# A change to a kernel

A Trainium2 kernel in raw Bass. Each change is traced through the code before it is run; then its result is given, and at the end why.

## The inputs

From the reference program:

~~~python
kernel_name = 'mk_early_fusion_d2_tok_img256_r4_ecc6dc'
~~~

The reference program's inputs, by name, type and shape:

~~~text
x: float32 [8, 1, 1024, 64]
txt: float32 [8, 32, 64]
L0_tok_d_gamma_batched: float32 [1024, 1024]
L0_tok_Wq: float32 [64, 64]
L0_tok_bq: float32 [64]
L0_tok_Wk: float32 [64, 64]
L0_tok_bk: float32 [64]
L0_tok_Wv: float32 [64, 64]
L0_tok_bv: float32 [64]
L0_tok_Wo: float32 [64, 64]
L0_tok_bo: float32 [64]
L0_tok_prelu_a: float32 []
L0_attn_qkv_w: float32 [64, 192]
L0_attn_qkv_b: float32 [192]
L0_attn_proj_w: float32 [64, 64]
L0_attn_proj_b: float32 [64]
L0_attn_rpb_table: float32 [127, 8]
L0_ffn_gate_w: float32 [64, 16]
L0_ffn_gate_b: float32 [16]
L0_ffn_w1: float32 [16, 64, 128]
L0_ffn_b1: float32 [16, 128]
L0_ffn_w2: float32 [16, 128, 64]
L0_ffn_b2: float32 [16, 64]
L0_ffn_gamma: float32 [64]
L0_ffn_beta: float32 [64]
L1_attn_Wq: float32 [64, 64]
L1_attn_Wkv: float32 [128, 64]
L1_attn_Wproj: float32 [64, 64]
L1_attn_bproj: float32 [64]
L1_ffn_ln1_w: float32 [64]
L1_ffn_ln2_w: float32 [64]
L1_ffn_wq: float32 [64, 64]
L1_ffn_wk: float32 [32, 64]
L1_ffn_wv: float32 [32, 64]
L1_ffn_wo: float32 [64, 64]
L1_ffn_router_w: float32 [8, 64]
L1_ffn_w1: float32 [8, 170, 64]
L1_ffn_w2: float32 [8, 64, 170]
L1_ffn_w3: float32 [8, 170, 64]
~~~

## The kernel

This version passes the check below. Parts that the changes do not touch are left out, as marked.

~~~python
from contextlib import ExitStack
import numpy as np
import concourse.bass as bass
from concourse import mybir
F32 = mybir.dt.float32
BF16 = mybir.dt.bfloat16
U32 = mybir.dt.uint32
ALU = mybir.AluOpType
ACT = mybir.ActivationFunctionType
AX = mybir.AxisListType
P = 128
B = 8
# ... lines 13 to 15 left out
C = 64
NT = 9
# ... lines 18 to 26 left out
    def sb(self, name, shape, dt=F32):
        return self.ctx.enter_context(self.nc.sbuf_tensor(f"{self.stage}_{name}", shape, dt))
# ... lines 29 to 46 left out
        nm = Names(nc, ctx, "cst")
# ... lines 48 to 58 left out
def at_least(eng, sem, value):
    if not isinstance(value, int) or value > 0:
        eng.wait_ge(sem, value)
def by_two(eng, step):
    step(0, 0, True, False)
    for it in range(0, (B - 2) // 2):
# ... lines 65 to 68 left out
    for it in range(0, (B - 2) // 2):
# ... lines 70 to 75 left out
def token_mix(nc, a, const, ps, h_out):
# ... lines 77 to 82 left out
    with ExitStack() as ctx:
        nm = Names(nc, ctx, "mix")
# ... lines 85 to 117 left out
        names = ("w_in", "gam_in", "gt_mm", "gt_cp", "wv_mm", "wv_cp", "wa_made", "wr_made", "wb_made", "wc_made",
                 "hi_made", "rest_made", "mid_made", "low_made", "xt_mm", "xt_cp", "qk_mm", "qhi_made", "qrest_made",
                 "qmid_made", "stacks_made", "v_mm", "v_made", "s_mm", "g_made", "pv_mm", "y_cp", "neg_made", "y_act",
                 "yt_mm", "res_made", "stored", "txt_out")
        S = dict(zip(names, nm.sems(*names)))
# ... lines 123 to 172 left out
        def _(pool):
            def front(b, par):
                pool.wait_ge(S["hi_made"], b + 1)
                pool.tensor_tensor(xrest[:, :, :], x[:, par, :, :], xs[:, :, 0, :], ALU.subtract).then_inc(S["rest_made"], 1)
                pool.wait_ge(S["mid_made"], b + 1)
                pool.tensor_tensor(xs[:, :, 2, :], xrest[:, :, :], xs[:, :, 1, :], ALU.subtract).then_inc(S["low_made"], 1)
# ... lines 179 to 181 left out
        def _(pe):
# ... lines 183 to 219 left out
            def scores(b, par, n, last):
# ... lines 221 to 231 left out
                mm.then_inc(S["s_mm"], 1)
            def weigh(b, par, i):
# ... lines 234 to 240 left out
                mm.then_inc(S["pv_mm"], 1)
# ... lines 242 to 267 left out
        def _(act):
            def front(b, par):
# ... lines 270 to 279 left out
                at_least(act, S["s_mm"], (b - 1) * NS)
# ... lines 281 to 294 left out
            def end(b, par):
                act.wait_ge(S["pv_mm"], (b + 1) * nt)
# ... lines 297 to 322 left out
        def _(dve):
            def rest(i):
                def part(b, par):
                    dve.wait_ge(S["qhi_made"], b * 4 + i + 1)
                    src = hi2[:, i, :] if i < 2 else kA[:, par, (i % 2) * BANK:(i % 2 + 1) * BANK]
                    dve.scalar_tensor_tensor(rest2[:, i, :], ps[:, QK_BANK[i], :], bqk[:, i // 2:i // 2 + 1], src, ALU.add,
                                             ALU.subtract).then_inc(S["qrest_made"], 1)
                return part
            def stack(i):
                def part(b, par):
                    cols = slice((i % 2) * BANK, (i % 2 + 1) * BANK)
                    dve.wait_ge(S["qmid_made"], b * 4 + i + 1)
                    if i < 2:
# ... lines 336 to 338 left out
                        dve.tensor_tensor(q2[0:C, par, cols], rest2[0:C, i, :], mid2[0:C, i, :], ALU.subtract)\
                            .then_inc(S["stacks_made"], 1)
                    else:
                        dve.tensor_copy(kC[0:C, par, cols], kA[0:C, par, cols])
                        dve.tensor_tensor(kC[C:P, par, cols], rest2[C:P, i, :], kB[C:P, par, cols], ALU.subtract)\
# ... lines 344 to 349 left out
            def activate(b, par):
                dve.wait_ge(S["y_cp"], b + 1)
                dve.tensor_scalar(neg[:, :], y[:, :], 0.0, slope[:, 0:1], ALU.min, ALU.mult).then_inc(S["neg_made"], 1)
# ... lines 353 to 358 left out
            def step(b, par, first, last):
                for n in range(NS):
                    dve.wait_ge(S["s_mm"], b * NS + n + 1)
                    at_least(dve, S["pv_mm"], b * nt + n // 2 - 1)
                    dve.tensor_tensor(g[:, n % 4, :], ps[:, n % 2, :], gamT[:, n // 2, (n % 2) * BANK:(n % 2 + 1) * BANK],
                                      ALU.mult).then_inc(S["g_made"], 1)
# ... lines 365 to 368 left out
            dve.tensor_tensor(wr[:, :], wf[:, :], wA[:, :], ALU.subtract).then_inc(S["wr_made"], 1)
            dve.wait_ge(S["wb_made"], 1)
            dve.tensor_tensor(wC[C:P, :], wr[C:P, :], wB[C:P, :], ALU.subtract).then_inc(S["wc_made"], 1)
# ... lines 372 to 385 left out
def heads_prep(nc, a, const, ps, h_in, qt_d, kt_d, qs_d, v_d, vt_d):
    H, D = 8, 8
    R = 64
    with ExitStack() as ctx:
        nm = Names(nc, ctx, "pre")
# ... lines 391 to 399 left out
        qs = nm.sb("qs", [P, NT, H * R], BF16)
# ... lines 401 to 408 left out
        (w_in, w_scaled, zeroed, ones_set, t_in, t_split, consts_set, st_made, agg_made, var_made, root_made,
         rstd_made, xn_made, xt_mm, xt_cp, qkv_mm, hi_made, rest_made, qmid_made, kmid_made, low_made, qt_mm, qt_cp, kt_cp,
         tail_cp, vt_made, q_out, k_out, vt_out, qs_out) = nm.sems(
            "w_in", "w_scaled", "zeroed", "ones_set", "t_in", "t_split", "consts_set", "st_made", "agg_made",
# ... lines 413 to 427 left out
        def _(sp):
            sp.dma_start(w[0:C, :], a["L0_attn_qkv_w"]).then_inc(w_in, 16)
            sp.dma_start(w[C:C + 1, :], a["L0_attn_qkv_b"].rearrange("(o c) -> o c", o=1)).then_inc(w_in, 16)
            sp.dma_start(t126[:, :], a["L0_attn_rpb_table"][126:127, :].broadcast_to([P, H])).then_inc(t_in, 16)
# ... lines 432 to 437 left out
            def step(b, par, ahead):
# ... lines 439 to 448 left out
                sp.dma_start(qs_d[bass.ds(b, 1)].rearrange("b p n -> (b p) n"), qs[:, :, :].rearrange("p t n -> p (t n)"))\
# ... lines 450 to 466 left out
        def _(pool):
            pool.memset(h[:, :, FULL, :], 0.0).then_inc(zeroed, 1)
            pool.memset(qs[:, :, :], 0.0).then_inc(zeroed, 1)
# ... lines 470 to 473 left out
            qh = qs[:, :, :].rearrange("p t (h r) -> p t h r", r=R)
# ... lines 475 to 478 left out
            for b in range(0, B):
                for m in range(NB):
# ... lines 481 to 484 left out
                    pool.tensor_copy(parts(qs, m, 3, 2), src.unsqueeze(2).broadcast_to([P, n * H, 2, D]))\
                        .then_inc(qmid_made, 1)
        @block.tensor
        def _(pe):
# ... lines 489 to 501 left out
            def step(b, par, first, last):
# ... lines 503 to 513 left out
                for c in range(9):
# ... lines 515 to 519 left out
                    if c < 8:
                        src, u = (ks if c % 2 else qs), c // 2
# ... lines 522 to 524 left out
                    else:
                        apart(pe, const)
                        for s, src in enumerate((qs, ks)):
# ... lines 528 to 535 left out
        def _(act):
# ... lines 537 to 546 left out
            def step(b, par, first, last):
# ... lines 548 to 553 left out
                for m in range(NB):
                    n = tiles(m)
                    act.wait_ge(qkv_mm, b * NB + m + 1)
                    for j in range(n):
                        for s, (x, slot0, step) in enumerate(((qs, 0, 1), (ks, 1, 2))):
# ... lines 559 to 586 left out
        def _(dve):
# ... lines 588 to 593 left out
            dve.tensor_scalar(w[:, 0:C], w[:, 0:C], float(D) ** -0.5, None, ALU.mult).then_inc(w_scaled, 1)
            dve.wait_ge(t_in, 16)
# ... lines 596 to 598 left out
            for i in range(3):
# ... lines 600 to 602 left out
                if i < 2:
                    dve.tensor_tensor(t126r[:, i, :], src, kh[:, 0, :, 3 + i], ALU.subtract).then_inc(t_split, 1)
                    dve.wait_ge(t_split, i + 1)
                    src = t126r[:, i, :]
            def norm(b, par):
# ... lines 608 to 620 left out
                for t in range(NT):
                    dve.tensor_scalar(xn[:, t, :], h[:, par, t, :], stats[:, t, 0:1], rstd[:, t:t + 1], ALU.subtract,
                                      ALU.mult).then_inc(xn_made, 1)
            def low(b, m):
                n = tiles(m)
                for s, (x, got, slot, has) in enumerate(((qs, 5, 5, 3), (ks, 0, 0, 2))):
                    dve.wait_ge((qmid_made, kmid_made)[s], b * NB + m + 1)
                    dve.tensor_tensor(parts(x, m, slot, 1)[:, :, 0, :],
                                      rest[:, m, s, 0:n * C].rearrange("p (a d) -> p a d", d=D),
                                      parts(x, m, has, 1)[:, :, 0, :], ALU.subtract).then_inc(low_made, 1)
            def step(b, par, first, last):
                if not last:
                    norm(b + 1, 1 - par)
                for m in range(NB):
# ... lines 635 to 638 left out
                    for s, (x, has) in enumerate(((qs, 0), (ks, 1))):
                        at_least(dve, low_made, (b - 1) * 2 * NB + 2 * m + s + 1)
                        got = ps[:, 3 + m, 0:n * 3 * C].rearrange("p (t c) -> p t c", c=3 * C)[:, :, s * C:(s + 1) * C]
                        dve.tensor_tensor(rest[:, m, s, 0:n * C].rearrange("p (t h d) -> p t h d", t=n, d=D),
                                          got.rearrange("p t (h d) -> p t h d", d=D),
                                          parts(x, m, has, 1)[:, :, 0, :].rearrange("p (t h) d -> p t h d", t=n),
                                          ALU.subtract).then_inc(rest_made, 1)
# ... lines 646 to 677 left out
def attend(nc, a, const, ps, stage, causal, qt_d, kt_d, v_d, vt_d, o_d, corner=None):
    U = 4
    PPB = kt_d.shape[1]
    pairs = B * PPB
# ... lines 682 to 686 left out
    NG, NC, NM = len(groups), sum(len(g) for _, g in groups), len(maxes)
# ... lines 688 to 693 left out
    with ExitStack() as ctx:
        nm = Names(nc, ctx, stage)
# ... lines 696 to 704 left out
        mrow = nm.sb("mrow", [P, NT, 2])
        mrest = nm.sb("mrest", [P, 2, NT, 2])
# ... lines 707 to 714 left out
        (set_up, mpart_set, ms_set, t_in, cor_rest, cor_hi, mask_set, s_mm, p_made, pv_mm, o_cp, mx_mm, mx_red, m_row, m_hi, m_r1,
         m_mid, c_made, t_mm, t_cp) = nm.sems(
            "set_up", "mpart_set", "ms_set", "t_in", "cor_rest", "cor_hi", "mask_set", "s_mm", "p_made", "pv_mm", "o_cp", "mx_mm", "mx_red", "m_row",
            "m_hi", "m_r1", "m_mid", "c_made", "t_mm", "t_cp")
# ... lines 719 to 721 left out
        IT = pairs // U
        NL = 16 * (4 if causal else 5)
        QT = 3
        AHEAD = 3 * round(NM * 0.28 / 3)
        BETWEEN = AHEAD // 3
        assert (NM + QT) % MRING == 0 and AHEAD - BETWEEN >= MRING
        side = ([("max", 1, m) for m in range(AHEAD, NM)] + [("max", 2, m) for m in range(BETWEEN)]
                + [("turn", 1, w) for w in range(QT)] + [("max", 2, m) for m in range(BETWEEN, AHEAD)])
# ... lines 730 to 736 left out
        def ms_rows(col):
            w = P if causal else C
            return ms[:, :, :].rearrange("p t (s r) -> p t s r", r=w)[:, :, :, col]
# ... lines 740 to 744 left out
        def _(sp):
            if not causal:
                sp.dma_start(t126[:, :], a["L0_attn_rpb_table"][126:127, :].broadcast_to([P, 8])).then_inc(t_in, 16)
                sp.dma_start(craw[:, :, :], corner).then_inc(t_in, 16)
# ... lines 749 to 758 left out
            if not causal:
                sp.wait_ge(set_up, 1)
            for u in range(U):
                load(0, u)
            for it in range(1, IT):
                for u in range(U):
                    sp.wait_ge(pv_mm, (it * U + u + 1 - U) * NG)
                    load(it, u)
        @block.gpsimd
        def _(pool):
            if causal:
                pool.memset(mask_kq[:, :], 0.0).then_inc(set_up, 1)
                pool.memset(mask_qk[:, :], 0.0).then_inc(set_up, 1)
                pool.wait_ge(set_up, 2)
# ... lines 773 to 776 left out
            else:
                pool.memset(qT[:, :, :, :], 0.0).then_inc(set_up, 1)
            def step(it):
                for u in range(U):
                    pool.wait_ge(o_cp, (it * U + u + 1) * 3)
# ... lines 782 to 789 left out
            for x in stored:
                pool.wait_ge(x, 16 * 2 * pairs)
        @block.tensor
        def _(pe):
            pe.wait_ge(mask_set if causal else cor_hi, 2 if causal else 3)
            eye = const["eye16"]
            def ring_free(pos, k, last):
# ... lines 797 to 800 left out
                elif last:
                    pe.wait_ge(mx_red, min(pair * NM + n + 1, pairs * NM))
                else:
                    pe.wait_ge(mx_red, pair * NM + n + 1)
            def max_scores(m, u, slot):
# ... lines 806 to 819 left out
                mm.then_inc(mx_mm, 1)
# ... lines 821 to 831 left out
            def side_step(it, u, pos, last):
# ... lines 833 to 838 left out
                if kind == "turn" and n == 0:
                    pe.wait_ge(c_made, k + ahead + 1)
# ... lines 841 to 848 left out
            for m in range(AHEAD):
                if m >= MRING:
                    pe.wait_ge(mx_red, m - MRING + 1)
# ... lines 852 to 854 left out
            def scores(it, u, g, last):
                t, chunks = groups[g]
                for c, (s, i, off) in enumerate(chunks):
                    n = u * NC + first_chunk[g] + c
                    pe.wait_ge(p_made, it * U * NC + n - 3 if n >= 4 else it * U * NC)
# ... lines 860 to 878 left out
                    mm.then_inc(s_mm, 1)
                    for pos in range(cut[first_chunk[g] + c], cut[first_chunk[g] + c + 1]):
                        side_step(it, u, pos, last)
            def values(it, u, g):
                t, chunks = groups[g]
                n0 = u * NC + first_chunk[g]
                if g == 0 or third_last[t - 1] == g - 1:
                    pe.wait_ge(o_cp, (it * U + u) * 3 + t)
                for c, (s, i, off) in enumerate(chunks):
                    pe.wait_ge(p_made, it * U * NC + n0 + c + 1)
# ... lines 889 to 899 left out
                mm.then_inc(pv_mm, 1)
# ... lines 901 to 914 left out
        def _(act):
# ... lines 916 to 931 left out
            def step(it, last):
                def out_third(u, t):
                    act.wait_ge(pv_mm, (it * U + u) * NG + third_last[t] + 1)
                    if t == 0:
                        act.wait_ge(stored[u % 2], (it * (U // 2) + u // 2) * 64)
                    act.activation(o[:, u % 2, t * TH:(t + 1) * TH], ps[:, 7, 0:TH], ACT.Identity).then_inc(o_cp, 1)
                pending = None
                for u in range(U):
                    for g, (t, chunks) in enumerate(groups):
                        for c, (s, i, off) in enumerate(chunks):
                            n = u * NC + first_chunk[g] + c
                            act.wait_ge(s_mm, it * U * NC + n + 1)
                            if n >= RING:
                                old = n - RING
                                act.wait_ge(pv_mm, it * U * NG + (old // NC) * NG + group_of[old % NC] + 1)
                            else:
                                act.wait_ge(pv_mm, it * U * NG)
                            kn = P if s is not None else 64
                            act.activation(p[0:kn, n % RING, off:TH], ps[0:kn, n % 4, off:TH], ACT.Exp)\
                                .then_inc(p_made, 1)
# ... lines 952 to 963 left out
            body(act, step)
        @block.vector
        def _(dve):
            dve.memset(mpart[:, :, :, :], -3e38).then_inc(mpart_set, 1)
            dve.memset(ms[:, :, :], 0.0).then_inc(ms_set, 1)
            dve.wait_ge(ms_set, 1)
            if not causal:
                for col in range(3, 6):
                    dve.memset(ms_rows(col), 1.0)
            if not causal:
                dve.wait_ge(t_in, 32)
                dve.tensor_tensor(cdel[:, 0, :].rearrange("p (m h) -> p m h", h=8), craw[:, :, :],
                                  t126[:, :].unsqueeze(1).broadcast_to([P, 160, 8]), ALU.subtract).then_inc(cor_rest, 1)
                for x in range(3):
                    dve.wait_ge(cor_rest, x + 1)
                    src = cdel[:, x, :].rearrange("p (m h) -> p h m", h=8)
                    dve.tensor_copy(cor[:, :, x, :], src).then_inc(cor_hi, 1)
                    if x < 2:
                        dve.wait_ge(cor_hi, x + 1)
                        dve.tensor_tensor(cdel[:, x + 1, :].rearrange("p (m h) -> p h m", h=8), src, cor[:, :, x, :],
                                          ALU.subtract).then_inc(cor_rest, 1)
            dve.wait_ge(mpart_set, 1)
            def make(k, u):
                for m, (s, j, i, k0, w) in enumerate(maxes):
                    place = (m - AHEAD if m >= AHEAD else side.index(("max", 2, m))) % MRING
                    dve.wait_ge(mx_mm, k * NM + m + 1)
                    n = rows(j)
                    dve.tensor_reduce(mpart[0:n, j, s, i:i + 1], ps[0:n, 4 + place, 0:w], AX.X, ALU.max)\
                        .then_inc(mx_red, 1)
                dve.wait_ge(mx_red, (k + 1) * NM)
                dve.tensor_reduce(mrow[:, :, :], mpart[:, :, :, :], AX.X, ALU.max).then_inc(m_row, 1)
                dve.wait_ge(m_row, k + 1)
                src = mrow
                at_least(dve, t_mm, k * QT)
                dve.tensor_scalar(ms_rows(RM), src[:, :, :], -1.0, None, ALU.mult).then_inc(m_hi, 1)
                dve.wait_ge(m_hi, k + 1)
                dve.scalar_tensor_tensor(mrest[:, 0, :, :], src[:, :, :], -1.0, ms_rows(RM), ALU.mult, ALU.subtract)\
                    .then_inc(m_r1, 1)
                dve.wait_ge(m_r1, k + 1)
                dve.tensor_copy(ms_rows(RM + 1), mrest[:, 0, :, :]).then_inc(m_mid, 1)
                dve.wait_ge(m_mid, k + 1)
                dve.tensor_tensor(ms_rows(RM + 2), mrest[:, 0, :, :], ms_rows(RM + 1), ALU.subtract)\
                    .then_inc(c_made, 1)
            def step(it, last):
                for u in range(U - 1 if last else U):
                    make(it * U + u + 1, (u + 1) % U)
            make(0, 0)
            body(dve, step)
def attend_heads(nc, a, const, ps, qt_d, kt_d, qs_d, v_d, vt_d, o_d, corner):
    stage = "att"
    U, PPB = 4, 4
    pairs = B * PPB
    IT = pairs // U
    D = 8
    DV = D + 1
    QT, MRING, PRING = 2, 3, 4
    units = [(t, i) for t in range(3) for i in (*range(FULL), None)]
    groups = [(t, [(t, i) for i in part]) for t in range(3) for part in ((0, 1), (2, 3), (4, 5), (6, 7), (None,))]
    NU, NG = len(units), len(groups)
    first_unit = [sum(len(g) for _, g in groups[:n]) for n in range(NG)]
    group_of = [n for n, (_, g) in enumerate(groups) for _ in g]
    third_last = [5 * t + 4 for t in range(3)]
# ... lines 1026 to 1032 stand in the diff
    place = [(m - AHEAD if m >= AHEAD else side.index(("max", 2, m))) % MRING for m in range(NM)]
    cut = [len(side) * c // NU for c in range(NU + 1)]
    with ExitStack() as ctx:
        nm = Names(nc, ctx, stage)
        qT = nm.sb("qT", [P, U, N], BF16)
        qm = nm.sb("qm", [P, 2, N], BF16)
        qs = nm.sb("qs", [P, U, NT, P], BF16)
        kT = nm.sb("kT", [P, U, N], BF16)
        kz = nm.sb("kz", [P, U, 2 * TT], BF16)
        qz = nm.sb("qz", [P, U, 2 * TT], BF16)
        v = nm.sb("v", [P, U, NT, 2, 32])
        vt = nm.sb("vt", [64, U, 2, 32])
        p = nm.sb("p", [P, PRING, 2, TH])
        o = nm.sb("o", [P, 2, N])
# ... lines 1047 to 1059 stand in the diff
        block = ctx.enter_context(nc.Block())
        NL = 16 * 9
        def half(s):
            return slice(s * C, (s + 1) * C)
        def body(eng, step):
            for it in range(0, IT - 1):
                step(it, False)
            step(IT - 1, True)
        @block.sync
        def _(sp):
            sp.dma_start(t126[:, :], a["L0_attn_rpb_table"][126:127, :].broadcast_to([P, 8])).then_inc(t_in, 16)
            sp.dma_start(craw[:, :, :], corner).then_inc(t_in, 16)
            def load(it, u):
                bi = bass.ds(it, 1)
                for dst, src in ((kT[:, u, :], kt_d[bi, u].rearrange("b p n -> (b p) n")),
                                 (qT[:, u, :], qt_d[bi, u].rearrange("b p n -> (b p) n")),
                                 (qs[:, u, :, :], qs_d[bi].rearrange("b p (t n) -> (b p) t n", t=NT)[:, :, u * P:(u + 1) * P]),
                                 (v[:, u, :, :, :], v_d[bi, u].rearrange("b p (t s d) -> (b p) t s d", t=NT, s=2)),
                                 (vt[:, u, :, :], vt_d[bi].rearrange("b p (h d) -> (b p) h d", d=32)[:, 2 * u:2 * u + 2, :])):
                    sp.dma_start(dst, src).then_inc(loads[u], 16)
                for x, d in ((kz, kt_d), (qz, qt_d)):
                    for s in range(2):
                        sp.dma_start(x[half(s), u, s * TT:(s + 1) * TT], d[bi, u, half(s), TX:N].rearrange("b p n -> (b p) n"))\
                            .then_inc(loads[u], 16)
            sp.wait_ge(set_up, 2)
            for u in range(U):
                load(0, u)
            for it in range(1, IT):
                for u in range(U):
                    sp.wait_ge(pv_mm, (it * U + u + 1 - U) * NG)
                    load(it, u)
        @block.gpsimd
# ... lines 1092 to 1105 stand in the diff
                pool.wait_ge(x, 16 * 2 * pairs)
        @block.tensor
        def _(pe):
            pe.wait_ge(cor_hi, 3)
            eye = const["eye16"]
            def ring_free(pos, k, last):
                kind, ahead, n = side[pos - MRING]
                pair = k + ahead - (pos < MRING)
                if kind == "turn":
                    pe.wait_ge(t_cp, pair * QT + n + 1)
                elif last:
                    pe.wait_ge(mx_red, min(pair * NM + n + 1, pairs * NM))
                else:
                    pe.wait_ge(mx_red, pair * NM + n + 1)
                apart(pe, const)
            def max_scores(m, u):
                kind, s, j, c = maxes[m]
                bank = 4 + place[m]
                if kind == "full":
                    near = j == 0 and c == 1
                    mm = pe.matmul(ps[:, bank, :], qT[half(s), u, j * P:(j + 1) * P], kT[half(s), u, c * BANK:(c + 1) * BANK],
                                   start=True, stop=not near)
                    if near:
                        for x in range(3):
                            mm = pe.matmul(ps[:, bank, 384:512], eye[:, :], cor[:, 2 * u + s, x, 0:P], start=False, stop=x == 2)
                elif kind == "keys":
                    for t in range(FULL):
                        out = ps[:, bank, t * TT:(t + 1) * TT]
                        mm = pe.matmul(out, qT[half(s), u, t * P:(t + 1) * P], kT[half(s), u, TX:N], start=True, stop=t > 0)
                        if t == 0:
                            for x in range(3):
                                mm = pe.matmul(out, eye[:, :], cor[:, 2 * u + s, x, P:160], start=False, stop=x == 2)
                else:
                    mm = pe.matmul(ps[0:2 * TT, bank, 0:TH], qz[:, u, :], kT[:, u, c * TH:(c + 1) * TH], start=True, stop=True)
                mm.then_inc(mx_mm, 1)
            def turn(w, u, pos):
                bank = ps[:, 4 + pos % MRING, :].bitcast(BF16)
                if w == 0:
                    for t in range(FULL):
                        mm = pe.transpose(bank[:, t * P:(t + 1) * P], qs[:, u, t, :], eye[:, :])
                else:
                    mm = pe.transpose(bank[:, 0:2 * TT], qs[0:2 * TT, u, FULL, :], eye[0:2 * TT, 0:2 * TT])
                mm.then_inc(t_mm, 1)
            def side_step(it, u, pos, last):
                kind, ahead, n = side[pos]
                if last and u + ahead >= U:
                    return
                k, slot = it * U + u, (u + ahead) % U
                if kind == "max" and n == 0:
                    pe.wait_ge(loads[slot], (it + (u + ahead) // U + 1) * NL)
                if kind == "turn" and n == 0:
                    pe.wait_ge(c_made, k + ahead + 1)
                ring_free(pos, k, last)
                if kind == "max":
                    max_scores(n, slot)
                else:
                    turn(n, slot, pos)
            pe.wait_ge(loads[0], NL)
            for m in range(AHEAD):
                if m > 0:
                    pe.wait_ge(mx_red, m)
                max_scores(m, 0)
            for pos in range(len(side)):
                side_step(-1, U - 1, pos, False)
            def scores(it, u, g, last):
                t, parts = groups[g]
                cols = slice(t * TH, (t + 1) * TH)
                for c, (_, i) in enumerate(parts):
                    n = u * NU + first_unit[g] + c
                    pe.wait_ge(p_made, it * U * NU + n - 1 if n >= 2 else it * U * NU)
# ... lines 1176 to 1190 left out
                    mm.then_inc(s_mm, 1)
                    for pos in range(cut[first_unit[g] + c], cut[first_unit[g] + c + 1]):
                        side_step(it, u, pos, last)
            def values(it, u, g):
                t, parts = groups[g]
                n0 = u * NU + first_unit[g]
                if g % 5 == 0:
                    pe.wait_ge(o_cp, (it * U + u) * 3 + t)
                for c, (_, i) in enumerate(parts):
                    pe.wait_ge(p_made, it * U * NU + n0 + c + 1)
# ... lines 1201 to 1209 left out
                            mm = pe.matmul(ps[32 * cg:32 * cg + 32, 7, 0:TH], v[:, u, i, s, :], p[:, r, s, :], start=i < 2,
                                           stop=i == FULL - 1)
                mm.then_inc(pv_mm, 1)
            def step(it, last):
                for u in range(U):
                    for g in range(NG):
                        if u == 0 and g == 0:
                            pe.wait_ge(t_cp, (it * U + 1) * QT)
                            scores(it, 0, 0, last)
                        if g + 1 < NG:
                            scores(it, u, g + 1, last)
                        elif u + 1 < U:
                            pe.wait_ge(t_cp, (it * U + u + 2) * QT)
                            scores(it, u + 1, 0, last)
                        values(it, u, g)
            body(pe, step)
        @block.scalar
        def _(act):
            def turned(k, u, w):
                bank = ps[:, 4 + side.index(("turn", 1, w)) % MRING, :].bitcast(BF16)
                act.wait_ge(t_mm, k * QT + w + 1)
                if w == 0:
                    cp = act.activation(qm[:, u % 2, 0:TX], bank[:, :], ACT.Identity)
                else:
                    for s in range(2):
                        cp = act.activation(qm[half(s), u % 2, TX:N], bank[half(s), s * TT:(s + 1) * TT], ACT.Identity)
                cp.then_inc(t_cp, 1)
            def step(it, last):
                def out_third(u, t):
                    act.wait_ge(pv_mm, (it * U + u) * NG + third_last[t] + 1)
                    if t == 0:
                        act.wait_ge(stored[u % 2], (it * (U // 2) + u // 2) * 64)
                    act.activation(o[:, u % 2, t * TH:(t + 1) * TH], ps[:, 7, 0:TH], ACT.Identity).then_inc(o_cp, 1)
                pending = None
                for u in range(U):
                    for g, (t, parts) in enumerate(groups):
                        for c, (_, i) in enumerate(parts):
                            n = u * NU + first_unit[g] + c
                            act.wait_ge(s_mm, it * U * NU + n + 1)
                            if n >= PRING:
                                old = n - PRING
                                act.wait_ge(pv_mm, it * U * NG + (old // NU) * NG + group_of[old % NU] + 1)
                            else:
                                act.wait_ge(pv_mm, it * U * NG)
                            bank = 2 * (n % 2)
                            if i is None:
                                e = act.activation(p[0:2 * TT, n % PRING, 0, :], ps[0:2 * TT, bank, 0:TH], ACT.Exp)
                            else:
                                e = act.activation(p[:, n % PRING, :, :], ps[:, bank:bank + 2, 0:TH], ACT.Exp)
                            e.then_inc(p_made, 1)
                            if not (last and u == U - 1):
                                for w in range(QT):
                                    if cut[n % NU] <= side.index(("turn", 1, w)) < cut[n % NU + 1]:
                                        turned(it * U + u + 1, (u + 1) % U, w)
                        if pending is not None:
                            out_third(*pending)
                            pending = None
                        if g == third_last[t]:
                            pending = (u, t)
                out_third(*pending)
            for w in range(QT):
                turned(0, 0, w)
# ... lines 1272 to 1278 stand in the diff
            for x in range(3):
                dve.wait_ge(cor_rest, x + 1)
                src = cdel[:, x, :].rearrange("p (m h) -> p h m", h=8)
                dve.tensor_copy(cor[:, :, x, :], src).then_inc(cor_hi, 1)
                if x < 2:
# ... lines 1284 to 1295 stand in the diff
                    elif kind == "keys":
                        red = dve.tensor_reduce(mpart[:, 0:FULL, s, 2],
                                                ps[:, bank, 0:FULL * TT].rearrange("p (t n) -> p t n", n=TT), AX.X, ALU.max)
                    else:
# ... lines 1300 to 1317 stand in the diff
            make(0, 0)
            body(dve, step)
def project(nc, a, const, ps, stage, heads, D, o_d, w_in_d, bias_d, res_d, h_out, least=None):
    NO = o_d.shape[1]
    DV = D + 1
    HR = heads * DV
    with ExitStack() as ctx:
        nm = Names(nc, ctx, stage)
        o = nm.sb("o", [HR, 2, NO, N])
        den = nm.sb("den", [P, NT, heads])
        osum = nm.sb("osum", [HR, 2, N])
        rden = nm.sb("rden", [P, NT, heads])
        att = nm.sb("att", [P, NT, C])
        arest = nm.sb("arest", [P, NT, C])
        xs = nm.sb("xs", [P, 2, NT, 4, C], BF16)
        x1 = nm.sb("x1", [P, NPAD], BF16)
        x2 = nm.sb("x2", [P, NPAD], BF16)
        wf = nm.sb("wf", [P, C])
        wr = nm.sb("wr", [P, C])
        wA = nm.sb("wA", [P, C], BF16)
        wB = nm.sb("wB", [P, C], BF16)
        wC = nm.sb("wC", [P, C], BF16)
        bias = nm.sb("bias", [P, C])
        res = nm.sb("res", [P, 2, NT, C])
        resb = nm.sb("resb", [P, NT, C])
        hn = nm.sb("hn", [P, NT, C])
        names = ("w_in", "wa_made", "wr_made", "wb_made", "wc_made", "tail_set", "sum_made", "ot_mm", "den_made",
                 "rden_made", "att_made", "hi_made", "rest_made", "mid_made", "low_made", "xt_mm", "xt_cp", "resb_made",
                 "y_mm", "hn_made", "stored")
        S = dict(zip(names, nm.sems(*names)))
        o_in = nm.sems("o_in0", "o_in1")
        res_in = nm.sems("res_in0", "res_in1")
        tail_in = nm.sems("tail_in0", "tail_in1")
        block = ctx.enter_context(nc.Block())
        SPAN = [(0, 7), (7, 8), (8, 9)]
        res_b = res_d.rearrange("(b n) c -> b n c", n=N)
        out_b = h_out.rearrange("(b n) c -> b n c", n=N)
        NW = 16 * (3 if bias_d is not None else 2)
        @block.sync
        def _(sp):
            for r in (0, C):
                sp.dma_start(wf[r:r + C, :], w_in_d).then_inc(S["w_in"], 16)
            if bias_d is not None:
                sp.dma_start(bias[:, :], bias_d.rearrange("(o c) -> o c", o=1).broadcast_to([P, C])).then_inc(S["w_in"], 16)
            sp.wait_ge(S["tail_set"], 3)
            def load(b, par):
                at_least(sp, S["sum_made"], b - 1)
                sp.dma_start(o[:, par, :, :], o_d[bass.ds(b, 1)].rearrange("b e r n -> r (b e) n")).then_inc(o_in[par], 16)
            def load_rows(b, par):
                bi = bass.ds(b, 1)
                at_least(sp, S["hn_made"], (b - 1) * 2)
                sp.dma_start(res[:, par, 0:FULL, :], res_b[bi, 0:TX, :].rearrange("b (t p) c -> p (b t) c", p=P)).then_inc(res_in[par], 16)
                sp.dma_start(res[0:TT, par, FULL, :], res_b[bi, TX:N, :].rearrange("b n c -> (b n) c")).then_inc(tail_in[par], 16)
            def store(b):
                bi = bass.ds(b, 1)
                sp.wait_ge(S["hn_made"], b * 2 + 2)
                sp.dma_start(out_b[bi, 0:TX, :].rearrange("b (t p) c -> p (b t) c", p=P), hn[:, 0:FULL, :]).then_inc(S["stored"], 16)
                sp.dma_start(out_b[bi, TX:N, :].rearrange("b n c -> (b n) c"), hn[0:TT, FULL, :]).then_inc(S["stored"], 16)
            for b in range(2):
                load(b, b)
                load_rows(b, b)
            load(2, 0)
# ... lines 1380 to 1392 left out
        def _(pool):
# ... lines 1394 to 1396 left out
            def rest(b, par):
                pool.wait_ge(S["hi_made"], b + 1)
                at_least(pool, S["low_made"], b)
                pool.tensor_tensor(arest[:, :, :], att[:, :, :], xs[:, par, :, 0, :], ALU.subtract).then_inc(S["rest_made"], 1)
            def low(b, par):
                pool.wait_ge(S["mid_made"], b + 1)
                pool.tensor_tensor(xs[:, par, :, 2, :], arest[:, :, :], xs[:, par, :, 1, :], ALU.subtract).then_inc(S["low_made"], 1)
# ... lines 1404 to 1492 left out
        def _(dve):
# ... lines 1494 to 1500 left out
            def front(b, par):
# ... lines 1502 to 1512 left out
                for i, (t0, t1) in enumerate(SPAN):
# ... lines 1514 to 1516 left out
                    dve.tensor_tensor(att[0:n, t0:t1, :].rearrange("p t (h d) -> p (t h) d", d=D), got[:, :, 0:D],
                                      rden[0:n, t0:t1, :].rearrange("p t h -> p (t h)").unsqueeze(2)
                                      .broadcast_to([n, (t1 - t0) * heads, D]), ALU.mult).then_inc(S["att_made"], 1)
# ... lines 1520 to 1539 left out
            dve.tensor_tensor(wr[:, :], wf[:, :], wA[:, :], ALU.subtract).then_inc(S["wr_made"], 1)
            dve.wait_ge(S["wb_made"], 1)
            dve.tensor_tensor(wC[C:P, :], wr[C:P, :], wB[C:P, :], ALU.subtract).then_inc(S["wc_made"], 1)
# ... lines 1543 to 1551 left out
def moe(nc, a, const, ps, stage, relu, E, h_in, outer, h_out, gate_w, gate_b, norm_w, w1_d, b1_d, w3_d, w2_d, b2_d,
# ... lines 1553 to 1558 left out
    U = 2
# ... lines 1560 to 1569 left out
    with ExitStack() as ctx:
        nm = Names(nc, ctx, stage)
# ... lines 1572 to 1628 left out
        S = dict(zip(names, nm.sems(*names)))
# ... lines 1630 to 1706 left out
        def _(pool):
# ... lines 1708 to 1719 left out
            def scale(j, par):
                pool.wait_ge(S["ln_made"], j + 1)
                pool.tensor_tensor(ln[:, 1, :, :], ln[:, 0, :, :], gb[:, 0, :].unsqueeze(1).broadcast_to([P, MT, C]),
                                   ALU.mult).then_inc(S["gamma_made"], 1)
# ... lines 1724 to 1887 left out
        def _(dve):
            def made(j, name):
                dve.wait_ge(S[name], j + 1)
            def norm_stats(j, par):
# ... lines 1892 to 1896 left out
                else:
                    dve.tensor_tensor(cen[:, :, :], h[:, par, :, :], h[:, par, :, :], ALU.mult).then_inc(S["st_made"], 1)
# ... lines 1899 to 1901 left out
                    dve.tensor_scalar(var[:, :], stats[:, :, 0], 1.0 / C, RMS_EPS, ALU.mult, ALU.add)\
                        .then_inc(S["var_made"], 1)
            def aggregate(j, par):
# ... lines 1905 to 1911 left out
                dve.tensor_tensor(cen[:, :, :], h[:, par, :, :], stats[:, :, 0:1].broadcast_to([P, MT, C]), ALU.subtract)\
                    .then_inc(S["cen_made"], 1)
            def norm(j, par):
# ... lines 1915 to 1918 left out
                if relu:
                    made(j, "cen_made")
                    dve.tensor_tensor(xn[:, par, :, :], cen[:, :, :], scale, ALU.mult).then_inc(S["xn_made"], 1)
                else:
                    dve.tensor_tensor(cen[:, :, :], h[:, par, :, :], scale, ALU.mult).then_inc(S["cen_made"], 1)
                    made(j, "cen_made")
                    dve.tensor_tensor(xn[:, par, :, :], cen[:, :, :], nw[:, :].unsqueeze(1).broadcast_to([P, MT, C]),
                                      ALU.mult).then_inc(S["xn_made"], 1)
# ... lines 1927 to 1939 left out
            def gap_(j, par):
                made(j, "max_made")
                dve.tensor_tensor(gap[:, :, :], lg[:, :, :], m8[:, :, 0:1].broadcast_to([P, MT, E]), ALU.subtract)\
# ... lines 1943 to 1954 left out
            def pick(j, par):
# ... lines 1956 to 1964 left out
                if relu:
                    done(dve.tensor_tensor(top[:, :, :], mask[:, :, :], ex[:, :, :], ALU.mult))
                else:
                    done(dve.tensor_reduce(tot[:, 0, :], ex[:, :, :], AX.X, ALU.add))
                    done(dve.reciprocal(tot[:, 1, :], tot[:, 0, :]))
                    done(dve.tensor_tensor(prob[:, :, :], ex[:, :, :], tot[:, 1, :].unsqueeze(2).broadcast_to([P, MT, E]),
                                           ALU.mult))
                    done(dve.tensor_tensor(top[:, :, :], mask[:, :, :], prob[:, :, :], ALU.mult))
            def share(j, par):
# ... lines 1974 to 1978 left out
                done(dve.tensor_tensor(wt[:, :, :], top[:, :, :], tot[:, 4, :].unsqueeze(2).broadcast_to([P, MT, E]),
                                       ALU.mult))
            def parts(j, par):
# ... lines 1982 to 1985 left out
                done(dve.tensor_tensor(wrest[:, :, :], wt[:, :, :], stk[:, :, 0:E], ALU.subtract))
                dve.tensor_copy(stk[:, :, E:2 * E], wrest[:, :, :]).then_inc(S["stk_made"], 1)
                dve.wait_ge(S["stk_made"], j * 3 + 2)
                dve.tensor_tensor(stk[:, :, 2 * E:E3], wrest[:, :, :], stk[:, :, E:2 * E], ALU.subtract)\
# ... lines 1990 to 2004 left out
            def moments(j, par):
# ... lines 2006 to 2012 left out
                dve.tensor_tensor(cen2[:, :, :], y1[:, :, :], stats2[:, :, 0:1].broadcast_to([P, MT, C]), ALU.subtract)\
                    .then_inc(S["end_made"], 1)
            def end_norm(j, par):
# ... lines 2016 to 2019 left out
                dve.tensor_tensor(ln[:, 0, :, :], cen2[:, :, :], rstd2[:, :].unsqueeze(2).broadcast_to([P, MT, C]), ALU.mult)\
# ... lines 2021 to 2030 left out
            def step(k, par, first, last):
                for n in range(NH):
# ... lines 2033 to 2036 left out
                    if not relu:
                        dve.tensor_tensor(sw[0:m, r, :, :], act1[0:m, r, :, :], ps[0:m, WB:WB + 2, 0:EN], ALU.mult)\
# ... lines 2039 to 2043 left out
                    dve.tensor_tensor(g[0:m, r, :, :], src[0:m, r, :, :], ps[0:m, bank:bank + 2, 0:EN], ALU.mult)\
# ... lines 2045 to 2052 left out
            if relu:
                dve.wait_ge(S["rows_in"], NROWS)
                for x in range(3):
# ... lines 2056 to 2059 left out
                    if x < 2:
                        dve.tensor_tensor(b2[:, (x + 1) % 2, :, :], b2[:, x % 2, :, :], b2s[:, x, :, :], ALU.subtract)\
# ... lines 2062 to 2065 left out
def linear_attn(nc, a, const, ps, h_in, o_d):
    H, D = 8, 8
    DV = D + 1
    with ExitStack() as ctx:
        nm = Names(nc, ctx, "lin")
# ... lines 2071 to 2090 left out
        names = ("w_in", "zeroed", "ones_set", "st_made", "agg_made", "var_made", "root_made", "rstd_made",
                 "xn_made", "xt_mm", "xt_cp", "kv_mm", "q_mm", "kneg_made", "qneg_made", "kexp_made", "qexp_made",
                 "kf_made", "qf_made", "va_made", "cx_mm", "cb_made", "o_mm", "o_cp")
        S = dict(zip(names, nm.sems(*names)))
# ... lines 2095 to 2117 left out
        def _(pool):
            pool.memset(h[:, :, FULL, :], 0.0).then_inc(S["zeroed"], 1)
            pool.memset(va[:, :, C:C + 1], 1.0).then_inc(S["ones_set"], 1)
            for b in range(0, B):
                pool.wait_ge(S["o_cp"], b * 3 + 3)
# ... lines 2123 to 2125 left out
        def _(pe):
# ... lines 2127 to 2136 left out
            def step(b, par, first, last):
# ... lines 2138 to 2145 left out
                at_least(pe, S["o_cp"], b * 3)
# ... lines 2147 to 2166 left out
        def _(act):
# ... lines 2168 to 2177 left out
            def step(b, par, first, last):
# ... lines 2179 to 2194 left out
                for j in range(3):
                    act.wait_ge(S["o_mm"], b * 3 + j + 1)
                    act.activation(o[:, j * TH:(j + 1) * TH], ps[0:H * DV, j, 0:TH], ACT.Identity).then_inc(S["o_cp"], 1)
# ... lines 2198 to 2201 left out
        def _(dve):
# ... lines 2203 to 2216 left out
            def norm(b, par):
# ... lines 2218 to 2221 left out
                for t in range(NT):
                    dve.tensor_scalar(xn[:, t, :], h[:, par, t, :], stats[:, t, 0:1], rstd[:, t:t + 1], ALU.subtract,
                                      ALU.mult).then_inc(S["xn_made"], 1)
            def step(b, par, first, last):
# ... lines 2226 to 2250 left out
                dve.tensor_tensor(cb[:, :, 0:D], ps[0:C, 6, 0:C].rearrange("c (h d) -> c h d", d=D), block_of[:, :, 0:D],
                                  ALU.mult).then_inc(S["cb_made"], 1)
                dve.tensor_tensor(cb[:, :, D], ps[0:C, 6, C:C + 1].broadcast_to([C, H]), block_of[:, :, D], ALU.mult)\
# ... lines 2254 to 2257 left out
def causal_prep(nc, a, const, ps, h_in, u_d, qt_d, kt_d, v_d, vt_d):
    HQ, HK, D = 4, 2, 16
    HR = HQ + HK
    with ExitStack() as ctx:
        nm = Names(nc, ctx, "cpr")
# ... lines 2263 to 2283 left out
        qs = nm.sb("qs", [P, NT, HQ, P], BF16)
# ... lines 2285 to 2293 left out
        S = dict(zip(names, nm.sems(*names)))
# ... lines 2295 to 2331 left out
        def _(pool):
            pool.memset(h[:, :, FULL, :], 0.0).then_inc(S["zeroed"], 1)
            pool.memset(qs[:, :, :, :], 0.0).then_inc(S["zeroed"], 1)
# ... lines 2335 to 2356 left out
        def _(pe):
            pe.wait_ge(S["w_in"], 64)
            pe.wait_ge(S["w_scaled"], 1)
            for b in range(0, B):
# ... lines 2361 to 2376 left out
                for c in range(HR + 1):
                    if c < HR:
                        src, i = (qs, c) if c < HQ else (ks, c - HQ)
# ... lines 2380 to 2382 left out
                    else:
                        bank = ps[:, c, :].bitcast(BF16)
                        for i in range(HR):
                            src, j = (qs, i) if i < HQ else (ks, i - HQ)
# ... lines 2387 to 2389 left out
        def _(act):
# ... lines 2391 to 2404 left out
            def step(b, par, first, last):
# ... lines 2406 to 2416 left out
                act.activation(slots(qs, 0, 3), rq[:, :, :, :].rearrange("p t h d -> p (t h) d").unsqueeze(2)
# ... lines 2418 to 2428 left out
                for i, (x, y, slot, step, n) in enumerate(((qs, dq, 3, 1, NT * HQ), (ks, dk, 2, 2, NT * HK))):
# ... lines 2430 to 2440 left out
        def _(dve):
# ... lines 2442 to 2448 left out
            dve.tensor_scalar(w[:, 0:C], w[:, 0:C], 0.25, None, ALU.mult).then_inc(S["w_scaled"], 1)
# ... lines 2450 to 2462 left out
            def norm1(b, par):
# ... lines 2464 to 2468 left out
                for t in range(NT):
                    dve.tensor_scalar(u[:, par, t, :], h[:, par, t, :], stats[:, t, 0:1], rstd[:, 0, t:t + 1], ALU.subtract,
                                      ALU.mult).then_inc(S["u_made"], 1)
                dve.wait_ge(S["u_made"], b * NT + NT)
                dve.tensor_tensor(usq[:, :, :], u[:, par, :, :], u[:, par, :, :], ALU.mult).then_inc(S["usq_made"], 1)
# ... lines 2474 to 2476 left out
                dve.tensor_scalar(var[:, 1, :], ssq[:, :], 1.0 / C, RMS_EPS, ALU.mult, ALU.add).then_inc(S["var2_made"], 1)
            def norm2(b, par):
# ... lines 2479 to 2482 left out
                for t in range(NT):
                    dve.scalar_tensor_tensor(xn[:, t, :], u[:, par, t, :], rstd[:, 1, t:t + 1], nw[:, :], ALU.mult, ALU.mult)\
                        .then_inc(S["xn_made"], 1)
            def step(b, par, first, last):
# ... lines 2487 to 2489 left out
                for c, (t0, t1) in enumerate(TILES):
# ... lines 2491 to 2494 left out
                    dve.tensor_tensor(straight[:, t0:t1, :, :], got, cos[:, t0:t1, :].unsqueeze(2)
                                      .broadcast_to([P, n, HR, D]), ALU.mult).then_inc(S["st_rope"], 1)
                    for lo, hi in ((0, half), (half, 0)):
                        dve.tensor_tensor(turned[:, t0:t1, :, lo:lo + half], got[:, :, :, hi:hi + half],
                                          sin[:, t0:t1, lo:lo + half].unsqueeze(2).broadcast_to([P, n, HR, half]), ALU.mult)\
# ... lines 2500 to 2508 left out
                for i, (x, y, slot) in enumerate(((qs, dq, 0), (ks, dk, 1))):
                    dve.wait_ge(S["hi_made"], b * 2 + i + 1)
                    dve.tensor_tensor(y[:, :, :], flat[i], slots(x, slot, 1)[:, :, 0, :], ALU.subtract)\
                        .then_inc(S["rest_made"], 1)
                for i, (x, y, has, slot) in enumerate(((qs, dq, 3, 5), (ks, dk, 2, 0))):
                    dve.wait_ge(S["mid_made"], b * 2 + i + 1)
                    dve.tensor_tensor(slots(x, slot, 1)[:, :, 0, :], y[:, :, :], slots(x, has, 1)[:, :, 0, :], ALU.subtract)\
# ... lines 2516 to 2641 left out
~~~

## The check

Each version is built for the chip and then run in the instruction-level simulator with its race detector on. The run must end, and the outputs must be finite and agree with the reference within bounds. A version can fail by a data race, a semaphore race, a deadlock, NaN or inf, wrong values, a read of memory that it has not written, or a refusal by the build. The simulator fills memory that was never written with NaN and refuses most reads of bytes that still belong to an earlier tile.

## Change 1, to the kernel above

~~~diff
--- before.py
+++ after.py
@@ -1026,7 +1026,7 @@
     maxes = [("full", s, j, c) for j in range(FULL) for c in range(2) for s in range(2)]
     maxes += [("keys", s, 0, 0) for s in range(2)] + [("query", 0, 0, c) for c in range(3)]
     NM = len(maxes)
-    AHEAD, BETWEEN = 9, 3
+    AHEAD, BETWEEN = 9, 6
     side = ([("max", 1, m) for m in range(AHEAD, NM)] + [("max", 2, m) for m in range(BETWEEN)]
             + [("turn", 1, w) for w in range(QT)] + [("max", 2, m) for m in range(BETWEEN, AHEAD)])
     assert len(side) % MRING == 0
@@ -1047,13 +1047,15 @@
         mpart = nm.sb("mpart", [P, NT, 2, 3])
         mrow = nm.sb("mrow", [P, NT, 2])
         mrest = nm.sb("mrest", [P, NT, 2])
+        mneg = nm.sb("mneg", [P, NT, 2])
+        zero = nm.sb("zero", [P, NT, 2])
         t126 = nm.sb("t126", [P, 8])
         cor = nm.sb("cor", [P, 8, 3, 160], BF16)
         craw = nm.sb("craw", [P, 160, 8])
         cdel = nm.sb("cdel", [P, 3, 160 * 8])
-        (set_up, mrow_set, t_in, cor_rest, cor_hi, s_mm, p_made, pv_mm, o_cp, mx_mm, mx_red, m_row, m_hi, m_r1, m_mid,
+        (set_up, mrow_set, t_in, cor_rest, cor_hi, s_mm, p_made, pv_mm, o_cp, mx_mm, mx_red, m_row, m_neg, m_hi, m_r1, m_mid,
          c_made, t_mm, t_cp) = nm.sems(
-            "set_up", "mrow_set", "t_in", "cor_rest", "cor_hi", "s_mm", "p_made", "pv_mm", "o_cp", "mx_mm", "mx_red", "m_row",
+            "set_up", "mrow_set", "t_in", "cor_rest", "cor_hi", "s_mm", "p_made", "pv_mm", "o_cp", "mx_mm", "mx_red", "m_row", "m_neg",
             "m_hi", "m_r1", "m_mid", "c_made", "t_mm", "t_cp")
         stored = nm.pool_dma(const, 2)
         loads = nm.sems("load0", "load1", "load2", "load3")
@@ -1092,14 +1094,33 @@
         def _(pool):
             pool.memset(kz[:, :, :], 0.0).then_inc(set_up, 1)
             pool.memset(qz[:, :, :], 0.0).then_inc(set_up, 1)
+            pool.memset(mrow[:, :, :], 0.0).then_inc(mrow_set, 1)
+            pool.memset(zero[:, :, :], 0.0).then_inc(mrow_set, 1)
+            def row_maxima(k, u):
+                def ms_rows(x):
+                    return qs[:, u, :, :].rearrange("p t (s r) -> p t s r", r=C)[:, :, :, x]
+                pool.wait_ge(m_row, (k + 1) * 3)
+                pool.tensor_tensor(mneg[:, :, :], zero[:, :, :], mrow[:, :, :], ALU.subtract).then_inc(m_neg, 1)
+                pool.wait_ge(m_neg, k + 1)
+                pool.tensor_copy(ms_rows(0), mneg[:, :, :]).then_inc(m_hi, 1)
+                pool.wait_ge(m_hi, k + 1)
+                pool.tensor_tensor(mrest[:, :, :], mneg[:, :, :], ms_rows(0), ALU.subtract).then_inc(m_r1, 1)
+                pool.wait_ge(m_r1, k + 1)
+                pool.tensor_copy(ms_rows(1), mrest[:, :, :]).then_inc(m_mid, 1)
+                pool.wait_ge(m_mid, k + 1)
+                pool.tensor_tensor(ms_rows(2), mrest[:, :, :], ms_rows(1), ALU.subtract).then_inc(c_made, 1)
             def step(it):
                 for u in range(U):
+                    if it * U + u + 1 < pairs:
+                        row_maxima(it * U + u + 1, (u + 1) % U)
                     pool.wait_ge(o_cp, (it * U + u + 1) * 3)
                     for g in range(4):
                         s, par = g // 2, g % 2
                         r = (2 * u + s) * DV
                         dst = o_d[bass.ds(it, 1), par, r:r + DV, :].rearrange("b p n -> (b p) n")
                         pool.dma_start(dst, o[32 * g:32 * g + DV, u % 2, :]).then_inc(stored[u % 2], 16)
+            pool.wait_ge(mrow_set, 2)
+            row_maxima(0, 0)
             for it in range(0, IT):
                 step(it)
             for x in stored:
@@ -1272,7 +1293,6 @@
             body(act, step)
         @block.vector
         def _(dve):
-            dve.memset(mrow[:, :, :], 0.0).then_inc(mrow_set, 1)
             dve.wait_ge(t_in, 32)
             dve.tensor_tensor(cdel[:, 0, :].rearrange("p (m h) -> p m h", h=8), craw[:, :, :],
                               t126[:, :].unsqueeze(1).broadcast_to([P, 160, 8]), ALU.subtract).then_inc(cor_rest, 1)
@@ -1284,12 +1304,11 @@
                     dve.wait_ge(cor_hi, x + 1)
                     dve.tensor_tensor(cdel[:, x + 1, :].rearrange("p (m h) -> p h m", h=8), src, cor[:, :, x, :],
                                       ALU.subtract).then_inc(cor_rest, 1)
-            dve.wait_ge(mrow_set, 1)
             def make(k, u):
-                def ms_rows(x):
-                    return qs[:, u, :, :].rearrange("p t (s r) -> p t s r", r=C)[:, :, :, x]
                 for m, (kind, s, j, c) in enumerate(maxes):
                     dve.wait_ge(mx_mm, k * NM + m + 1)
+                    if m == 0:
+                        at_least(dve, m_row, k * 3)
                     bank = 4 + place[m]
                     if kind == "full":
                         red = dve.tensor_reduce(mpart[:, j, s, c:c + 1], ps[:, bank, :], AX.X, ALU.max)
@@ -1300,18 +1319,10 @@
                         red = dve.tensor_reduce(mpart[0:2 * TT, FULL, 0, c:c + 1], ps[0:2 * TT, bank, 0:TH], AX.X, ALU.max)
                     red.then_inc(mx_red, 1)
                 dve.wait_ge(mx_red, (k + 1) * NM)
+                at_least(dve, m_neg, k)
                 dve.tensor_reduce(mrow[:, 0:FULL, :], mpart[:, 0:FULL, :, :], AX.X, ALU.max).then_inc(m_row, 1)
                 for s in range(2):
                     dve.tensor_reduce(mrow[0:2 * TT, FULL, s:s + 1], mpart[0:2 * TT, FULL, 0, :], AX.X, ALU.max).then_inc(m_row, 1)
-                dve.wait_ge(m_row, (k + 1) * 3)
-                dve.tensor_scalar(ms_rows(0), mrow[:, :, :], -1.0, None, ALU.mult).then_inc(m_hi, 1)
-                dve.wait_ge(m_hi, k + 1)
-                dve.scalar_tensor_tensor(mrest[:, :, :], mrow[:, :, :], -1.0, ms_rows(0), ALU.mult, ALU.subtract)\
-                    .then_inc(m_r1, 1)
-                dve.wait_ge(m_r1, k + 1)
-                dve.tensor_copy(ms_rows(1), mrest[:, :, :]).then_inc(m_mid, 1)
-                dve.wait_ge(m_mid, k + 1)
-                dve.tensor_tensor(ms_rows(2), mrest[:, :, :], ms_rows(1), ALU.subtract).then_inc(c_made, 1)
             def step(it, last):
                 for u in range(U - 1 if last else U):
                     make(it * U + u + 1, (u + 1) % U)
~~~

### Trace

1. The hunks, in order.
 - `BETWEEN` goes from 3 to 6: the order of `side`, hence `place`, `cut` and the use of PSUM banks 4 to 6.
 - New SBUF tensors `mneg` and `zero`, both `[P, NT, 2]` F32; new semaphore `m_neg`.
 - Pool: memsets of `mrow` and `zero` on `mrow_set`; `row_maxima` with five instructions on `m_neg`, `m_hi`, `m_r1`, `m_mid`, `c_made`; calls in `step` and before the loop.
 - DVE loses the memset of `mrow`.
 - DVE loses `dve.wait_ge(mrow_set, 1)` and `ms_rows`, and gains `at_least(dve, m_row, k * 3)`.
 - DVE gains `at_least(dve, m_neg, k)` and loses the wait on `m_row` and the four split instructions.

2. `side` with `BETWEEN` 6. FULL is 8 (t runs over 9 tiles, the last partial), so NM = 32 + 2 + 3 = 37. `side` holds 28 + 6 + 2 + 3 = 39 entries, and 39 % 3 = 0, so the assert holds. Max 1 takes positions 0 to 27, max 2 with m 0..5 takes 28 to 33, the turns 34 and 35, and m 6..8 take 36 to 38. Does a bank agree with its position? For m >= 9, `m - AHEAD` is the position itself; for m < 9 `side.index` is used; `turn` uses `pos % MRING`. All agree. Position 0 has `side[-3]` = max 2 m = 6, at position 36, bank slot 0, with pair k + 1: the right previous user. Position 37 waits on turn 0 through `t_cp`, and position 34 on max 2 m = 3. The prologue loop over m < 9 waits `pe.wait_ge(mx_red, m)`, so each waits for all earlier ones whatever their slots. The ring closes.

3. The last trip. With `last` and u = 2, max 2 is skipped, while the turns (ahead 1) run. Position 34 then has `min(pair * NM + n + 1, pairs * NM)` with a pair that does not exist, so it waits for `pairs * NM`. All max 1 entries of the last pair stand at positions 0 to 27, already issued, so the DVE reaches that count. At u = 3 everything is skipped. No stall.

4. Do the turns land where ACT expects them? `cut[24]` = 39*24//27 = 34 and `cut[25]` = 36, so both turns fall in unit 24; ACT computes the same from `cut` and `side.index`. Position 37 lies in unit 26 (`cut[26]` = 37) and waits `t_cp` from ACT after exp of unit 24. That exp needs `pv_mm` for unit 20, group 11, whose `values` is issued before the scores of group 13. It closes.

5. Deadlock through the Pool queue. Pool order is row_maxima(0), then for each pair k: row_maxima(k+1), then the wait `o_cp >= 3(k+1)`, then stores. PE at unit 24 of pair k needs `c_made >= k + 2`, so Pool must first get past `o_cp >= 3k`, the last third of pair k-1. ACT copies that third after group 0 of pair k, and the PE issues the last `values` of pair k-1 right after scores(k, 0), well before unit 24. ACT's `stored` wait concerns pair k-2, stored by Pool before row_maxima(k). DVE's `m_neg >= k` comes from row_maxima(k-1). In the prologue the PE waits `c_made` 1, DVE make(0) needs only the 37 maxima issued by position 27, and six max 2 entries of slot 1 wait on `loads[1]`. Positions 31 to 33 need reductions of pair 1, which DVE performs once make(0) ends. No cycle.

6. New operands. All the Pool instructions use SBUF only. `ms_rows` is BF16 in `qs`, and Pool already writes BF16 in `xs` of `token_mix`. The unpacked tuple and the names agree in order, with `m_neg` added in both. SBUF growth is 2 * 9 * 2 * 4 = 144 bytes per partition before padding: small. Nothing for the build to object to.

7. Rewriting `mrow`, `mpart`, `mneg`, `mrest` from pair to pair. DVE waits `m_neg >= k` before overwriting `mrow`: that is the Pool's read for pair k-1. `mpart` waits on `m_row >= 3k`, the previous reads. Pool's `mneg` is read last by the `mrest` subtraction, which is awaited by `m_r1`. Pool's last read of `mrest` increments `c_made`, which Pool itself does not await; does anything order the next write of `mrest`? The PE turns of pair k wait for `c_made`, the remaining max 1 of pair k+1 follow these on the PE, then `mx_mm`, then `m_row` of k+1, which Pool awaits. Closed by that chain.

8. `qs` writes moved to Pool. `row_maxima` waits `m_row`, which follows `mx_mm`, which follows the PE's wait on `loads[slot]` at NL; the loaded rows are in place first. PE reads after `c_made`, on Pool's last instruction, with `m_hi` and `m_mid` awaited before it. Closed.

9. The initial zero of `mrow`. Pool writes it: `pool.memset(mrow[:, :, :], 0.0).then_inc(mrow_set, 1)`. Who awaits `mrow_set`? Only `pool.wait_ge(mrow_set, 2)`, on Pool. The diff takes `dve.wait_ge(mrow_set, 1)` away. DVE's first write is `dve.tensor_reduce(mrow[:, 0:FULL, :], ...)` in make(0, 0), preceded by `at_least(dve, m_neg, 0)`, which emits no wait at all since the value is 0. Its two later reductions write rows of tile FULL, also covered by the memset.

10. Is there an indirect order from the memset to DVE? DVE's earlier waits are `t_in` (SP DMAs issued without a wait), `cor_rest`, `cor_hi`, `mx_mm` and `mx_red`. `mx_mm` goes back to the PE, which waited on `cor_hi` and `loads[0]`; the loads go back to `sp.wait_ge(set_up, 2)`. `set_up` is incremented by the memsets of `kz` and `qz`, both before the `mrow` memset in Pool's program. So the chain carries completion of `qz`, not of the `mrow` memset issued after it. The reverse order is missing too: Pool waits for nothing before that memset.

11. Could another edge do it? Pool's first increment after its `mrow_set` wait is `m_neg` 1, which DVE awaits only in make(1, ...). `c_made`, awaited by the PE at position 34, comes after row_maxima(0), which itself awaits m_row 3, so after the first `mrow` writes. ACT supplies `t_cp`, later still. The Trainium skill's architecture overview says engines are independent processors that synchronise only through semaphores. The two writes of `mrow` on Pool and DVE are unordered. Timewise the memset would normally end far earlier, and the values would then be right, but nothing in the program says so.

12. Weighing: the ring, the queues, the rewrites and the operands close. The one fault is the write of `mrow` by Pool against the first write by DVE, unordered on every schedule. The forecast is that the race detector reports a data race on `mrow` in the first pair; a pass remains possible only if it judges by actual timing.

Verdict before the run: it fails with a data race (chance of passing: 10 in 100).

### Result

The version failed with a data race.

~~~text
RaceCondition: Single-core race (core 0)
WRITE(att_mrow) without proper synchronization with prior op WRITE(att_mrow) which is Pool instruction #76, but this WRITE is only synchronized with Pool instructions through #75.
Prior Instruction I-5518 :  PL Memset out=[dt.float32@att_mrow_set:[[18, 128], [1, 18]]] mode=Const constant=0  update:S[att_mrow_set]++1
Current Instruction I-20487 : DVE TensorReduce wait:S[att_mx_red]>=37 out=[dt.float32@att_mrow_set:[[18, 128], [1, 16]]] in=[dt.float32@att_mpart_set:[[54, 128], [3, 16], [1, 3]]] op=AluOpType.max axis=AxisListType.X  update:S[att_m_row]++1
~~~

## Trying a fix

Steps 9 to 11 found this: Pool #76 is the `mrow` memset, I-20487 the first DVE reduction, synchronised only through #75. The repair must restore a DVE wait on `mrow_set`; count 2 covers both Pool memsets, whichever finishes first.

~~~diff
--- before.py
+++ after.py
@@ -1305,4 +1305,5 @@
                     dve.tensor_tensor(cdel[:, x + 1, :].rearrange("p (m h) -> p h m", h=8), src, cor[:, :, x, :],
                                       ALU.subtract).then_inc(cor_rest, 1)
+            dve.wait_ge(mrow_set, 2)
             def make(k, u):
                 for m, (kind, s, j, c) in enumerate(maxes):
~~~

The wait stands before `make(0, 0)`, so all three first reductions into `mrow` follow the memset. Pool waits for nothing before its four memsets, so no cycle arises, and no further increment of `mrow_set` is printed. Later rewrites are ordered by `m_neg`, and `mrest` by the chain through `c_made`, `mx_mm` and `m_row`. The remaining risk is a second fault in the longer `BETWEEN` or the Pool split that the early stop hid; it seems small. Chance of passing: 88 in 100.

The patched version passed the check.

The run confirms that the added wait on `mrow_set` removes the race and that no second fault shows in this check; it says nothing of a chip, since the patched version was not run on one. The patch cures the fault and keeps the whole change. It gives up only DVE starting its pair work before both Pool memsets end; DVE needs just the one of `mrow`. The "must" of the try says too much: any order from the `mrow` memset to DVE's first reduction would serve, and a wait on `mrow_set` is the direct one. `BETWEEN` 6 was not tested alone.

## Why change 1 failed

The rule that decides is that two writes of the same bytes from two engines need an order between them; the Trainium skill's architecture overview calls unsynced concurrent access to the same memory a real hazard. Before the change, memset and reductions were all on DVE, with a wait between them.

On a chip a late memset would overwrite maxima. It is issued very early, so whether it ever would be late is unclear (not run).

The trace in hindsight. Steps 9 and 10 decided it. The 37 in the message confirms the NM of step 2.

Step 8 is false in "the PE's wait on `loads[slot]` at NL": in `side_step` the code waits for `(it + (u + ahead) // U + 1) * NL`, which equals NL only for a slot's first load. Its conclusion stands.

Step 1 is false in naming `cut` among the things that change: `cut` depends only on `len(side)` and `NU`, and `len(side)` stays 39. Step 5's order around group 0 of pair k holds only inside a trip. At `u = 3` the PE issues the last `values`, and ACT runs the closing `out_third(*pending)`, before the next trip's group 0. That is earlier still, so the conclusion of step 5 stands.

Step 6 rests on a left-out line for the dtype of `xs` in `token_mix`; `xs` in `project`, which Pool also writes, is printed as BF16. Step 11's "would normally end far earlier" is a guess.

The patched version settles, for the simulator, the doubts over the ring, the queues and the reuse of `mneg` and `mrest`.

To carry over. When a write of a buffer moves to another engine, check that the next access of the same bytes on the old engine is still ordered after it, by a wait on its semaphore or by a chain that carries its completion. A chain through earlier instructions of the same queue does not cover a later one.
